# A change to a kernel

A Trainium2 kernel in raw Bass. Each change is traced through the code before it is run; then its result is given, and at the end why.

## The inputs

From the reference program:

~~~python
kernel_name = 'mk_decoder_postln_d2_seqx_r8_8b4b5c'
~~~

The reference program's inputs, by name, type and shape:

~~~text
x: float32 [4, 256, 256]
ctx_2048: float32 [4, 64, 256]
L0_attn_w_attn: float32 [256, 768]
L0_attn_b_attn: float32 [768]
L0_attn_w_proj: float32 [256, 256]
L0_attn_b_proj: float32 [256]
L0_xattn_Wq: float32 [256, 256]
L0_xattn_bq: float32 [256]
L0_xattn_Wk: float32 [256, 256]
L0_xattn_bk: float32 [256]
L0_xattn_Wv: float32 [256, 256]
L0_xattn_bv: float32 [256]
L0_xattn_Wo: float32 [256, 256]
L0_xattn_bo: float32 [256]
L0_ffn_router_w: float32 [256, 64]
L0_ffn_router_bias: float32 [64]
L0_ffn_wg: float32 [64, 256, 64]
L0_ffn_wu: float32 [64, 256, 64]
L0_ffn_wd: float32 [64, 64, 256]
L0_ffn_swg: float32 [2, 256, 256]
L0_ffn_swu: float32 [2, 256, 256]
L0_ffn_swd: float32 [2, 256, 256]
L1_attn_w_qkv: float32 [256, 768]
L1_attn_w_out: float32 [256, 256]
L1_xattn_Wq: float32 [256, 256]
L1_xattn_bq: float32 [256]
L1_xattn_Wkv: float32 [256, 512]
L1_xattn_bkv: float32 [512]
L1_xattn_Wp: float32 [256, 256]
L1_xattn_bp: float32 [256]
L1_ffn_gate_w: float32 [256, 8]
L1_ffn_w0: float32 [8, 256, 512]
L1_ffn_w1: float32 [8, 256, 512]
L1_ffn_wo: float32 [8, 512, 256]
L1_ffn_decoder_segment_ids: int32 [4, 256]
L1_ffn_decoder_positions: int32 [4, 256]
~~~

## The kernel

This version passes the check below. Parts that the changes do not touch are left out, as marked.

~~~python
import concourse.bass as bass
from concourse import mybir
from contextlib import ExitStack
BATCH, SEQ, DIM = 4, 256, 256
CTX = 64
HEADS, HEAD_DIM = 16, 16
TILE = 128
TILES = BATCH * SEQ // TILE
CHUNKS = DIM // TILE
GROUPS = HEADS // 4
SCALE = HEAD_DIM ** -0.5
EPS = 1e-5
RSQRT_SEED = 1597463007.0
# ... lines 14 to 20 left out
        self.experts, self.picks, self.hidden, self.stage = experts, picks, hidden, stage
        self.tiles = BATCH * SEQ * picks // TILE + experts
        assert self.tiles % 4 == 0
        self.hT_banks, self.y_banks = ((6, 4), (7, 5)) if hidden < 128 else ((6, 6), (7, 7))
MOE0, MOE1 = Moe(64, 4, 64, 0), Moe(8, 2, 512, 1)
# ... lines 26 to 31 left out
def decoder_kernel(nc: bass.Bass, t: dict, out: bass.AP, stages: int = 99):
    f32, bf16, f16 = mybir.dt.float32, mybir.dt.bfloat16, mybir.dt.float16
    i32, u32 = mybir.dt.int32, mybir.dt.uint32
    ALU, ACT, AX = mybir.AluOpType, mybir.ActivationFunctionType, mybir.AxisListType
    with ExitStack() as ctx:
# ... lines 37 to 61 left out
        x_res = sb("x_res", [128, TILES, DIM])
# ... lines 63 to 75 left out
        y_acc = sb("y_acc", [128, TILES, DIM])
# ... lines 77 to 81 left out
        spacer = sb("spacer", [128, 1])
        stats = sb("stats", [128, TILES, 6])
        mean_var = sb("mean_var", [128, TILES, 2])
        rs_bits = sb("rs_bits", [128, TILES], i32)
        rs_y, rs_t, rs_v = sb("rs_y", [128, TILES]), sb("rs_t", [128, TILES]), sb("rs_v", [128, TILES])
# ... lines 87 to 108 left out
        work = sb("work", [128, 14340])
# ... lines 110 to 183 left out
        const_loaded, const_ready, x_loaded, ctx_loaded, stored = map(
            sem, ("const_loaded", "const_ready", "x_loaded", "ctx_loaded", "stored"))
# ... lines 186 to 188 left out
        class Signals:
            by_dma = ("sent", "loaded", "stored", "fetched")
            def __init__(self, sems, before=None):
                self.sems = sems
                self.before = before or {n: 0 if n in self.by_dma else 1 for n in sems}
            def __getitem__(self, name):
                return self.sems[name]
            def __call__(self, name, n, buf=None):
                done = self.before[name]
                s = self.sems[name] if buf is None else self.sems[name][buf]
                return s, n + done if done else n
# ... lines 200 to 211 stand in the diff
        SELF1 = CROSS0.after(attention_counts(GROUPS, ("k_psum", "v_psum", "k_ready", "max_ready")))
        CROSS1 = SELF1.after(attention_counts(HEADS, ("shift_ready", "q_ready", "oT_psum")))
# ... lines 214 to 220 stand in the diff
        moe_sems["loaded"] = [sem(f"ffn_loaded{i}") for i in range(4)]
        moe_sems["stored"] = [sem(f"ffn_stored{i}") for i in range(4)]
# ... lines 223 to 234 stand in the diff
        router_w = [sb(f"router_w{m.stage}", [128, CHUNKS, m.experts]) for m in (MOE0, MOE1)]
        router_bias = sb("router_bias", [128, 64])
        QKV1 = Signals({n: sem(f"self1_{n}") for n in ("tok_ready", "qkv_ready", "vT_psum")})
        PARTS1 = Signals({n: sem(f"parts1_{n}") for n in ("psum", "ready")})
        kv1_sems = {n: sem(f"kv1_{n}") for n in ("k_psum", "v_psum", "k_ready", "vq_ready", "vT_psum",
                                                 "v_ready", "zeroed")}
        ctx_sems = {n: sem(f"ctx_{n}") for n in ("T_psum", "T_ready", "k_psum", "v_psum", "k_ready", "v_ready", "zeroed", "step")}
        zeroed, qbias1_ready = sem("zeroed"), sem("qbias1_ready")
        LAST = (None, SELF0, CROSS0, FFN0, SELF1, CROSS1, FFN1)[min(stages, 6)]
        block = ctx.enter_context(nc.Block())
        def batches(eng, before, heads, after):
            before(0)
            with eng.Fori(0, BATCH - 1) as b:
                heads(b, True)
                before(b + 1)
                after(b)
            heads(BATCH - 1, False)
            after(BATCH - 1)
        class Steps:
            def __init__(self, eng, s, turn, steps):
                self.eng, self.s, self.steps, self.n = eng, s, steps, 0
                self.base = turn * steps if steps else 0
            def __call__(self, ins):
                self.n += 1
                ins.then_inc(self.s, 1)
                self.eng.wait_ge(self.s, self.base + self.n)
            def done(self):
                assert self.n == self.steps, self.n
# ... lines 263 to 266 left out
        def _(sp):
            def tile_traffic(sp, moe, S):
                def load(j, u):
                    sp.dma_start(xg[u], sorted_x[moe.stage][bass.ds(j * TILE, TILE), :]).then_inc(S["loaded"][u], 16)
                def turn(j, u, load_next=True, store_last=True):
                    if load_next:
                        sp.wait_ge(*S("t_psum", j + 1))
                        load(j + 4, u)
                    if store_last:
                        v = (u + 1) % 4
                        sp.wait_ge(*S("y_copied", j - 2))
                        sp.dma_start(sorted_y[moe.stage][bass.ds((j - 3) * TILE, TILE), :], y_tile[v])\
                          .then_inc(S["stored"][v], 16)
                sp.wait_ge(*S("sent", 16 * TILES * moe.picks))
# ... lines 281 to 289 left out
            sp.dma_start(const[:], t["const"][:, 0:C_CAUSAL1]).then_inc(const_loaded, 16)
            sp.dma_start(causal_f, t["const"][:, C_CAUSAL1:C_COLS]).then_inc(const_loaded, 16)
            sp.dma_start(x_res[:], t["x"].rearrange("(i p) d -> p i d", p=128)).then_inc(x_loaded, 16)
            def attention_weights(lot):
                for n in W_ATTN:
                    if W_ATTN[n] == lot:
                        sp.dma_start(w_in[n], t[n].rearrange("(c p) n -> p c n", p=128)).then_inc(w_loaded[lot], 16)
                for n in BIAS_COL:
                    if BIAS_COL[n] == lot:
                        sp.dma_start(bias_col[n], t[n]).then_inc(w_loaded[lot], 16)
                for n in BIAS_ROW:
                    if BIAS_ROW[n] == lot:
                        sp.dma_start(bias_row[n], t[n].partition_broadcast(128)).then_inc(w_loaded[lot], 16)
            attention_weights(0)
            sp.dma_start(ctx_tok[:], t["ctx_2048"].rearrange("(i p) d -> p i d", p=128)).then_inc(ctx_loaded, 16)
            attention_weights(1)
            sp.dma_start(router_w[0][:], t["L0_ffn_router_w"].rearrange("(c p) n -> p c n", p=128)).then_inc(router_loaded[0], 16)
            sp.dma_start(router_bias[:], t["L0_ffn_router_bias"].partition_broadcast(128)).then_inc(router_loaded[0], 16)
            sp.dma_start(router_w[1][:], t["L1_ffn_gate_w"].rearrange("(c p) n -> p c n", p=128)).then_inc(router_loaded[1], 16)
            for w, n in ((shared_in[0], "L0_ffn_swg"), (shared_in[1], "L0_ffn_swu"), (shared_out, "L0_ffn_swd")):
                sp.dma_start(w, t[n].rearrange("(c p) n -> p c n", p=128)).then_inc(shared_loaded, 16)
            sp.wait_ge(zeroed, 2)
            for m in (MOE0, MOE1):
                z = sorted_x[m.stage].rearrange("(p r) d -> p r d", p=128)
                for r in range(0, m.tiles, 8):
                    sp.dma_start(z[:, r:r + 8, :], zeros[:].unsqueeze(1).to_broadcast([128, 8, DIM])).then_inc(zero_filled, 16)
# ... lines 316 to 321 left out
            if stages >= 3:
                if stages >= 4:
                    sp.wait_ge(*FFN0("sum_psum", BATCH))
# ... lines 325 to 327 left out
            if stages >= 4:
                sp.wait_ge(*FFN0("y_psum", MOE0.tiles))
                for q in range(4):
                    sp.dma_start(expert_in[:, q * 4096:(q + 1) * 4096], t["expert_in1"][:, q * 4096:(q + 1) * 4096])\
                      .then_inc(expert_loaded[1], 16)
                for q in range(2):
                    sp.dma_start(expert_out[:, q * 4096:(q + 1) * 4096], t["expert_out1"][:, q * 4096:(q + 1) * 4096])\
# ... lines 335 to 343 stand in the diff
            def transposes(dst, src):
                for kc in range(CHUNKS):
                    for i in range(2):
                        last = tr(dst[:, kc * 256 + i * 128:kc * 256 + (i + 1) * 128],
                                  src[:, i, kc * 128:(kc + 1) * 128], ident)
                return last
            def features_out(dst, w, c0, src):
# ... lines 351 to 371 left out
            def project_out(S, b, wo):
                pe.wait_ge(*S("o_ready", (b + 1) * GROUPS))
                transposes(bank[X_BANK], o_tok).then_inc(S["oT_psum"], 1)
                pe.wait_ge(*S("oT_ready", b + 1))
                tokens_out(bank[PROJ_BANK], oT, wo, 0).then_inc(S["proj_psum"], 1)
# ... lines 377 to 379 left out
            def before(b):
# ... lines 381 to 386 left out
            def heads(b, more):
                pe.wait_ge(*S("q_ready", b + 1))
                for i in range(HEADS + 5):
                    if i < HEADS:
                        rr, c, m = head_rows(i)
                        if i % 8 == 0:
                            pe.wait_ge(*S("km_ready", b * CHUNKS + i // 8 + 1))
# ... lines 394 to 400 left out
                    if 2 <= i < HEADS + 2:
# ... lines 402 to 405 left out
                        elif h == 0:
                            pe.wait_ge(*S("y_ready", b))
# ... lines 408 to 411 left out
                    if 3 <= i < HEADS + 3:
                        h = i - 3
                        if h == 0:
                            pe.wait_ge(*S("v_ready", b + 1))
# ... lines 416 to 429 left out
            pe.wait_ge(*SELF0("x_ready", 1))
# ... lines 431 to 440 left out
            pe.wait_ge(ctx_sems["v_ready"], 1)
            S = CROSS0
            def before(b):
                transpose_in(S, b)
                features_out(bank[Q_BANK], w_in["L0_xattn_Wq"], 0, xT).then_inc(S["q_psum"], 1)
            def heads(b, more):
                pe.wait_ge(*S("q_ready", b + 1))
                pe.wait_ge(*S("km_ready", (b + 1) * CHUNKS))
                for i in range(GROUPS + 4):
                    if i < GROUPS:
                        rr, c, _ = head_rows(4 * i)
# ... lines 452 to 457 left out
                    if 2 <= i < GROUPS + 2:
# ... lines 459 to 462 left out
                        elif g == 0:
                            pe.wait_ge(*S("y_ready", b))
# ... lines 465 to 469 left out
                    if 3 <= i < GROUPS + 3:
                        g = i - 3
                        if g == 0:
                            pe.wait_ge(*S("v_ready", b + 1))
# ... lines 474 to 484 left out
            def router(S, moe):
                def before(b):
# ... lines 487 to 497 left out
            def count_tokens(S, moe):
                E = moe.experts
                pe.wait_ge(*S("mask_ready", 1))
# ... lines 501 to 511 left out
            def expert_tiles(S, moe):
                H = moe.hidden
# ... lines 514 to 517 left out
                def experts(row, j, n):
                    src = tile_expert[0:1, row, bass.ds(j, n)]
                    _, v = nc.values_load_multi_w_load_instructions(
                        src, engines=PEe, min_val=0, max_val=(moe.experts - 1) >> row,
                        skip_runtime_bounds_check_because="routing clamps them to the experts there are")
                    return v
                def turn(j, u, e_gu, e_d, first=True, second=True, third=True, fourth=True):
# ... lines 525 to 529 left out
                    if second:
                        a = (u + 1) % 2
                        pe.wait_ge(*S("t_ready", j))
                        for n in range(1 if small else 2):
                            for kc in range(CHUNKS):
                                dst = bank[2 + a + 2 * n][:, 0:(2 * H if small else H)]
# ... lines 536 to 563 left out
                with pe.Fori(1, moe.tiles // 4) as q:
                    j = q * 4
                    _, e = nc.values_load_multi_w_load_instructions(
# ... lines 567 to 583 left out
            def before(b):
# ... lines 585 to 617 left out
            def full_heads(S, b, quantised):
                vv, pT = (v32_b, probsT_b) if quantised else (v32, probsT)
                for i in range(HEADS + 5):
# ... lines 621 to 658 left out
                    if 3 <= i < HEADS + 3:
                        h = i - 3
                        if h == 0 and not quantised:
                            pe.wait_ge(*S("v_ready", b + 1))
# ... lines 663 to 673 left out
            pe.wait_ge(*FFN0("x_ready", 1))
            S = SELF1
            def before(b):
                transpose_in(S, b)
                for n, bk, done in ((1, K_BANK, "k_psum"), (0, Q_BANK, "q_psum"), (2, V_BANK, "v_psum")):
                    if n == 2:
                        pe.wait_ge(*S("o_ready", b * GROUPS))
                    tokens_out(bank[bk], xT, w_in["L1_attn_w_qkv"], n * DIM).then_inc(S[done], 1)
# ... lines 682 to 684 left out
            def after(b):
                pe.wait_ge(*S("oT_ready", b + 1))
                tokens_out(bank[PROJ_BANK], oT, w_in["L1_attn_w_out"], 0).then_inc(S["proj_psum"], 1)
# ... lines 688 to 691 left out
            pe.wait_ge(*SELF1("x_ready", 1))
# ... lines 693 to 710 left out
            pe.wait_ge(kv1_sems["v_ready"], 1)
# ... lines 712 to 715 left out
            def before(b):
# ... lines 717 to 727 left out
            pe.wait_ge(*CROSS1("x_ready", 1))
# ... lines 729 to 734 left out
        def _(act):
            A = nc.scalar.activation
            def rows_in(S, b):
                act.wait_ge(*S("xT_psum", b))
                act.wait_ge(*S("xbo_ready", b))
                A(xb, x_res[:, bass.ds(b * 2, 2), :], ACT.Copy).then_inc(S["xb_ready"], 1)
# ... lines 741 to 749 left out
            def group_out(S, b, g, done):
                act.wait_ge(*S("pv_psum", done))
# ... lines 752 to 754 left out
            def outputs_T(S, b, bias):
                act.wait_ge(*S("oT_psum", b + 1))
                for c in range(CHUNKS):
                    last = A(oT[:, c, :], bank[X_BANK][:, c * 256:(c + 1) * 256], ACT.Identity, bias=bias[:, c:c + 1])
                last.then_inc(S["oT_ready"], 1)
# ... lines 760 to 763 left out
            def before(b):
# ... lines 765 to 770 left out
                last.then_inc(S["v_ready"], 1)
# ... lines 772 to 790 left out
            act.wait_ge(*SELF0("x_ready", 1))
# ... lines 792 to 805 left out
            last.then_inc(ctx_sems["v_ready"], 1)
            S = CROSS0
            def before(b):
                rows_T(S, b)
                query_out(S, b, qbias[1])
            def heads(b, more):
                for g in range(GROUPS + 3):
# ... lines 813 to 815 left out
                    if 2 <= g < GROUPS + 2:
                        act.wait_ge(*S("pT_psum", b * GROUPS + g - 1))
                        if g >= 4:
# ... lines 819 to 824 stand in the diff
            rows_in(S, 0)
            batches(act, before, heads, lambda b: outputs_T(S, b, bias_col["L0_xattn_bv"]))
            if stages == 2:
                return
            def route_exp(S, moe):
                act.wait_ge(*S("exp_in", 1))
                A(expw[:, :, 0:moe.experts], expw[:, :, 0:moe.experts], ACT.Exp).then_inc(S["exp_ready"], 1)
            def expert_tiles(S, moe):
                H = moe.hidden
                def turn(j, u, first=True, second=True, early=False):
# ... lines 835 to 840 left out
                    if second:
                        a = (u + 1) % 2
                        act.wait_ge(*S("gu_psum", j))
                        if not early:
                            act.wait_ge(*S("h_ready", j - 2))
                        A(silu_g[a][:, 0:H], bank[2 + a][:, 0:H], ACT.Silu).then_inc(S["act_ready"], 1)
                for j in range(4):
                    turn(j, j, second=j >= 1, early=j < 2)
                with act.Fori(1, moe.tiles // 4) as q:
# ... lines 850 to 856 stand in the diff
                def before(b):
                    act.wait_ge(*S("xT_psum", b + 1))
# ... lines 859 to 868 stand in the diff
            def before(b):
                act.wait_ge(*S("xT_s_psum", b + 1))
                act.wait_ge(*S("g_psum", b * 4))
                A(xT_s.rearrange("p c n -> p (c n)"), bank[SX_BANK][:], ACT.Copy).then_inc(S["xT_s_ready"], 1)
            def hidden(b, more):
                if more:
# ... lines 875 to 890 left out
            act.wait_ge(*FFN0("x_ready", 1))
            S = SELF1
            def before(b):
# ... lines 894 to 900 left out
            def heads(b, more):
                for h in range(HEADS + 3):
                    if h == 1:
# ... lines 904 to 908 left out
                        last.then_inc(S["v_ready"], 1)
                    if h < HEADS:
# ... lines 911 to 913 left out
                        for i in range(2):
                            last = A(probs[h % 3][:, i * SEQ:(i + 1) * SEQ], bank[S_BANKS[h % 3]][:, i * SEQ:(i + 1) * SEQ],
# ... lines 916 to 921 stand in the diff
            rows_in(S, 0)
            batches(act, before, heads, lambda b: None)
            if stages == 4:
                return
            act.wait_ge(*SELF1("x_ready", 1))
            def parts_out(dst, lot, first, last):
# ... lines 928 to 933 left out
            A(v32_b[:, :, :, 0:HEAD_DIM], bank[Q_BANK][:].rearrange("p (i h d) -> p i h d", i=2, h=HEADS), ACT.Copy)\
                .then_inc(kv1_sems["v_ready"], 1)
            parts_out(k_parts, 0, 0, 4)
            S = CROSS1
            def heads(b, more):
                parts_out(q_parts, b + 1, 0, 4)
                for h in range(HEADS + 3):
# ... lines 941 to 946 left out
                    if h < HEADS:
# ... lines 948 to 950 left out
                        for i in range(2):
                            last = A(probs[h % 3][:, i * SEQ:(i + 1) * SEQ], bank[S_BANKS[h % 3]][:, i * SEQ:(i + 1) * SEQ],
                                     ACT.Exp, bias=shift[:, h, i:i + 1], scale=q_scale[:, i, h:h + 1],
# ... lines 954 to 959 stand in the diff
            def after(b):
                act.wait_ge(*S("oT_psum", b + 1))
                for c in range(CHUNKS):
                    last = A(oT[:, c, :], bank[X_BANK][:, c * 256:(c + 1) * 256], ACT.Copy, scale=v_scale[:, c:c + 1])
                last.then_inc(S["oT_ready"], 1)
            rows_in(S, 0)
            batches(act, lambda b: rows_T(S, b), heads, after)
            if stages == 5:
# ... lines 968 to 974 stand in the diff
        def _(dve):
            V = nc.vector
            def normalise_group(S, b, g, step, summed=False):
# ... lines 978 to 982 left out
                else:
                    step(V.reciprocal(inv, o[:, :, :, HEAD_DIM]))
# ... lines 985 to 1021 stand in the diff
            V.tensor_copy(causal_b[:], const[:, C_CAUSAL:C_CAUSAL + 128]).then_inc(const_ready, 1)
            V.tensor_copy(tri_b[:], const[:, C_TRI:C_TRI + 128])
# ... lines 1024 to 1031 left out
            V.tensor_scalar(qbias[0][:], bias_col["L0_attn_b_attn"][:, 0:2], SCALE, None, ALU.mult).then_inc(const_ready, 1)
            S = SELF0
            def before(b):
                dve.wait_ge(*S("k_psum", b + 1))
                dve.wait_ge(*S("km_ready", b * CHUNKS))
                for c in range(CHUNKS):
                    last = V.tensor_scalar(kT[:, c, :], bank[K_BANK][:, c * 256:(c + 1) * 256],
                                           bias_col["L0_attn_b_attn"][:, 2 + c:3 + c], None, ALU.add)
# ... lines 1040 to 1046 stand in the diff
                        V.tensor_reduce(neg_max[:, h, 0:1], s[:, 0:128], AX.X, ALU.max, negate=True)
                        V.tensor_reduce(neg_max[:, h, 1:2], s[:, 128:384], AX.X, ALU.max, negate=True)\
                            .then_inc(S["max_ready"], 1)
# ... lines 1050 to 1052 left out
                            dve.wait_ge(*S("pv_psum", b * HEADS + h - 3))
                        V.tensor_copy(probsT[h % 2][:, 0:384], bank[PT_BANKS[h % 2]][:, 0:384]).then_inc(S["pT_ready"], 1)
                    if h >= 8 and h % 4 == 0:
# ... lines 1056 to 1063 stand in the diff
            V.tensor_scalar(qbias[1][:], bias_col["L0_xattn_bq"], SCALE, None, ALU.mult).then_inc(qbias1_ready, 1)
            V.memset(v32[:, 0], 0.0).then_inc(ctx_sems["zeroed"], 1)
# ... lines 1066 to 1070 left out
            dve.wait_ge(ctx_sems["v_ready"], 1)
            S = CROSS0
            def before(b):
                for a in range(2):
                    pp = slice(64 * a, 64 * a + 64)
                    last = V.tensor_copy(v32[pp, 0, a::2, 0:HEAD_DIM],
                                         cv[pp, bass.ds(b, 1), :].rearrange("p o (h a d) -> p (o h) a d", a=2, d=HEAD_DIM)[:, :, a, :])
# ... lines 1078 to 1084 stand in the diff
                            dve.wait_ge(*S("pT_psum", b * GROUPS + 1))
                        s = bank[S_BANKS[i % 3]][:].rearrange("p (i m k) -> p i m k", i=2, m=4)
                        m = neg_max[:, 4 * i:4 * i + 4, :].rearrange("p m i -> p i m")
                        step(V.tensor_reduce(m, s, AX.X, ALU.max, negate=True))
                        V.tensor_tensor(probs[i % 3][:].rearrange("p (i m k) -> p i m k", i=2, m=4), s,
                                        m.unsqueeze(3).to_broadcast([128, 2, 4, CTX]), ALU.add)\
                            .then_inc(S["shift_ready"], 1)
                    if i >= 4:
# ... lines 1093 to 1100 stand in the diff
                E, K = moe.experts, moe.picks
                TK = TILES * K
# ... lines 1103 to 1105 left out
                each_pick = lambda x: x.unsqueeze(2).to_broadcast([128, TILES, K, E])
                if moe is MOE0:
# ... lines 1108 to 1120 left out
                with nc.allow_low_precision("the mask is 0 or 1"):
                    V.tensor_reduce(mask_b[:, :, 0:E], oh.rearrange("p (i k) e -> p i e k", k=K), AX.X, ALU.add)\
                        .then_inc(S["mask_ready"], 1)
                beside(1)
                step(V.tensor_reduce(row_t[0], lg, AX.X, ALU.max))
                V.tensor_tensor(ew, lg, row_t[0].unsqueeze(2).to_broadcast([128, TILES, E]), ALU.subtract)\
                    .then_inc(S["exp_in"], 1)
                dve.wait_ge(*S("exp_ready", 1))
# ... lines 1129 to 1135 left out
                dve.wait_ge(*S("rank_psum", 1))
                cnt, tiles, upto, first, _ = [c[:, 0:E] for c in counts]
# ... lines 1138 to 1150 left out
                dve.sem_inc(S["placed"], 1)
# ... lines 1152 to 1154 left out
                V.tensor_scalar(e_diag, ident, e_col[1], None, ALU.mult).then_inc(S["e_ready"], 1)
                beside(3)
                dve.wait_ge(*S("e_psum", 1))
# ... lines 1158 to 1166 left out
                dve.sem_inc(S["routed"], 1)
            def expert_tiles(S, moe):
                H = moe.hidden
                small = moe is MOE0
                def turn(j, u, second=True, third=True, fourth=True, early=0, stored=None):
                    if second:
# ... lines 1173 to 1181 left out
                        else:
                            V.tensor_tensor(hid[a], silu_g[a], bank[4 + a][:], ALU.mult).then_inc(S["h_ready"], 1)
                    if third:
# ... lines 1185 to 1187 left out
                        if small:
                            V.tensor_scalar(hidT[u % 2][:, 0:128], bank[moe.hT_banks[u % 2]][:, 0:128], tile_half[:, bass.ds(j - 2, 1)],
                                            None, ALU.mult).then_inc(S["hT_ready"], 1)
                        else:
                            V.tensor_copy(hidT[u % 2], bank[moe.hT_banks[0]][:]).then_inc(S["hT_ready"], 1)
                    if fourth:
                        v = (u + 1) % 4
                        dve.wait_ge(*S("y_psum", j - 2))
                        if early == 0:
                            dve.wait_ge(*S("stored", (j - 3) // 4 * 16 if stored is None else stored, v))
# ... lines 1198 to 1205 left out
                for u in range(3):
                    turn(moe.tiles + u, u, second=u == 0, third=u <= 1)
            def combine(S, moe, step):
                for n in range(TILES * moe.picks):
                    i, k = n // moe.picks, n % moe.picks
                    dve.wait_ge(*S("fetched", 16 * (n // 8 + 1), n % 8))
                    ins = V.scalar_tensor_tensor(y_acc[:, i, :], y_pick[n % 8], pick_w[:, i, k:k + 1], y_acc[:, i, :],
# ... lines 1213 to 1221 stand in the diff
                    V.tensor_copy(logits[:, bass.ds(b * 2, 2), 0:moe.experts],
                                  bank[K_BANK][:, 0:128].rearrange("p (i e) -> p i e", i=2)[:, :, 0:moe.experts])\
                        .then_inc(S["logit_ready"], 1)
                dve.wait_ge(*S("logit_ready", BATCH))
            S = FFN0
            collect_logits(S, MOE0)
            dve.wait_ge(router_loaded[0], 32)
            step = Steps(dve, steps["ffn0"], 0, None)
# ... lines 1230 to 1242 left out
            route(S, MOE0, step, lambda n: parts[n]())
            summed(1)
            for b in (2, 3):
                hidden(b)
                summed(b)
# ... lines 1248 to 1254 stand in the diff
                for st in range(2):
                    last = V.transpose(dst[st].rearrange("p a j i -> p j a i"),
                                       src[:, st, :].rearrange("p (j d) -> p j d", d=HEAD_DIM).unsqueeze(2)
                                       .to_broadcast([128, HEADS, 2, HEAD_DIM]))
                return last
            def by_head(src, dst, step):
                step(blocks_T(src, dup))
                for st in range(2):
                    last = V.tensor_scalar(dst(st), dup[st][:, 0], parity[:, 0:1], None, ALU.mult)
                step(last)
# ... lines 1265 to 1272 stand in the diff
                                              AX.X, ALU.max, negate=True)
                        if quantised:
                            step(ins)
                            ins = V.tensor_tensor(shift[:, h, :], neg_max[:, h, :], q_scale[:, :, h], ALU.mult)
                        ins.then_inc(S["max_ready"], 1)
                    if 2 <= h < HEADS + 2:
                        if quantised:
                            dve.wait_ge(*S("shift_ready", b * HEADS + h - 1))
                        else:
                            dve.wait_ge(*S("pT_psum", b * HEADS + h - 1))
                        if h >= 4:
                            dve.wait_ge(*S("pv_psum", b * HEADS + h - 3))
                        if quantised:
                            with nc.allow_low_precision("whole numbers up to 255 are exact"):
                                V.tensor_scalar(probsT_b[h % 2], p_shifted[h % 2], ROUND, None, ALU.subtract)\
                                    .then_inc(S["pT_ready"], 1)
                        else:
                            V.tensor_copy(probsT[h % 2], bank[PT_BANKS[h % 2]][:]).then_inc(S["pT_ready"], 1)
                    if h >= 8 and h % 4 == 0:
                        normalise_group(S, b, h // 4 - 2, step, summed=quantised)
# ... lines 1293 to 1298 left out
            def before(b):
                step = Steps(dve, steps["self1_in"], b, 3)
                dve.wait_ge(*QKV1("tok_ready", b * 3 + 1))
                dve.wait_ge(*S("km_ready", b * CHUNKS))
# ... lines 1303 to 1305 left out
                for n, src, dst in ((1, q_tok, dup), (2, v_tok, dup_v)):
                    dve.wait_ge(*QKV1("tok_ready", b * 3 + n + 1))
                    step(blocks_T(src, dst))
                    dve.sem_inc(QKV1["qkv_ready"], 1)
# ... lines 1310 to 1316 stand in the diff
                by_head(o_tok, by_pos(oT), step)
# ... lines 1318 to 1325 stand in the diff
            step = Steps(dve, steps["kv1"], 0, None)
            V.memset(v32_b, 0.0).then_inc(kv1_sems["zeroed"], 1)
            heads_of = lambda x: x.rearrange("p i (h d) -> p i h d", h=HEADS)
            def quantise(x, s, step):
                step(V.tensor_reduce(s, heads_of(x), AX.X, ALU.max, apply_absolute_value=True))
                step(V.tensor_scalar(s, s, 1 / LEVELS, 1e-8, ALU.mult, ALU.max))
# ... lines 1332 to 1343 left out
            rows = k_int.rearrange("p i (h d) -> p (i h) d", h=HEADS)
# ... lines 1345 to 1368 left out
            def before(b):
                step = Steps(dve, steps["cross1_in"], b, 7)
# ... lines 1371 to 1376 left out
                with nc.allow_low_precision("whole numbers up to 127 are exact"):
                    step(V.tensor_scalar(expanded, q_int.rearrange("p i (h d) -> p (i h) d", h=HEADS).unsqueeze(2)
                                         .to_broadcast([128, 2 * HEADS, 4, HEAD_DIM]), ROUND - LEVELS, ROUND,
                                         ALU.max, ALU.subtract))
                dve.sem_inc(S["k_ready"], 1)
# ... lines 1382 to 1392 stand in the diff
            collect_logits(S, MOE1)
            V.tensor_copy(y_acc[:], x_res[:]).then_inc(S["y_init"], 1)
            step = Steps(dve, steps["ffn1"], 0, None)
            route(S, MOE1, step)
# ... lines 1397 to 1403 stand in the diff
            for signals in (SELF0, FFN0, QKV1, PARTS1):
                for n, s in signals.sems.items():
                    if n not in signals.by_dma:
                        pool.sem_inc(s, 1)
            def residual_rows(S, b, bias):
                pool.wait_ge(*S("xb_ready", b + 1))
                pool.wait_ge(*S("y_ready", b))
                P.tensor_tensor(xbo[:], xb[:], bias[:].unsqueeze(1).to_broadcast([128, 2, DIM]), ALU.add)\
                    .then_inc(S["xbo_ready"], 1)
            def masked_keys(S, b, src, n):
                for c in range(CHUNKS):
                    P.tensor_tensor(kTm[:, c, :, 0:n], src(c).to_broadcast([128, 4, n]),
                                    head_mask.unsqueeze(2).to_broadcast([128, 4, n]), ALU.mult)\
                        .then_inc(S["km_ready"], 1)
# ... lines 1418 to 1435 left out
            def send_rows(S, moe):
                pool.wait_ge(*S("placed", 1))
                pool.wait_ge(zero_filled, 16 * (MOE0.tiles + MOE1.tiles) // 8)
                for n in range(TILES * moe.picks):
                    P.indirect_dma_start(out=sorted_x[moe.stage],
                                         out_offset=bass.IndirectOffsetOnAxis(ap=pos[:, n:n + 1], axis=0),
                                         in_=x_res[:, n // moe.picks, :], in_offset=None).then_inc(S["sent"], 16)
            def fetch_outputs(S, moe):
                for v in range(4):
                    pool.wait_ge(*S("stored", 16 * moe.tiles // 4, v))
# ... lines 1446 to 1456 left out
            with pool.Fori(0, BATCH) as b:
                pool.wait_ge(*S("k_ready", b + 1))
                for st in range(2):
# ... lines 1460 to 1464 left out
                    last.then_inc(S["km_ready"], 1)
# ... lines 1466 to 1529 left out
~~~

## The check

Each version is built for the chip and then run in the instruction-level simulator with its race detector on. The run must end, and the outputs must be finite and agree with the reference within bounds. A version can fail by a data race, a semaphore race, a deadlock, NaN or inf, wrong values, a read of memory that it has not written, or a refusal by the build. The simulator fills memory that was never written with NaN and refuses most reads of bytes that still belong to an earlier tile.

## Change 1, to the kernel above

~~~diff
--- before.py
+++ after.py
@@ -200,12 +200,12 @@
             def after(self, counts):
                 return Signals(self.sems, {n: self.before[n] + counts.get(n, 0) for n in self.sems})
         once = ("xb_ready", "xbo_ready", "xT_psum", "xT_ready", "q_psum", "k_psum", "v_psum", "q_ready", "k_ready",
-                "v_ready", "oT_psum", "oT_ready", "proj_psum", "y_ready", "stats_ready")
+                "v_ready", "oT_psum", "oT_ready", "proj_psum", "y_ready")
         per_group = ("ot_ready", "back_psum", "o_ready")
         per_head = ("s_psum", "max_ready", "shift_ready", "p_ready", "pT_psum", "pT_ready", "pv_psum")
         def attention_counts(n, never):
             c = {**{k: BATCH for k in once}, **{k: BATCH * GROUPS for k in per_group}, **{k: BATCH * n for k in per_head},
-                 "km_ready": BATCH * CHUNKS, "x_ready": 1}
+                 "km_ready": BATCH * CHUNKS, "x_ready": 2}
             return {k: v for k, v in c.items() if k not in never}
         SELF0 = Signals({n: sem(f"att_{n}") for n in once + per_group + per_head + ("km_ready", "x_ready")})
         CROSS0 = SELF0.after(attention_counts(HEADS, ("shift_ready",)))
@@ -214,7 +214,7 @@
         per_batch = ("xb_ready", "xT_psum", "xT_ready", "logit_psum", "logit_ready")
         shared_batch = ("xb_s_ready", "xT_s_psum", "xT_s_ready", "y_init", "sum_psum")
         shared = ("g_psum", "silu_ready", "hid_ready")
-        single = ("mask_ready", "exp_in", "exp_ready", "rank_psum", "e_ready", "e_psum", "routed", "x_ready", "stats_ready", "placed")
+        single = ("mask_ready", "exp_in", "exp_ready", "rank_psum", "e_ready", "e_psum", "routed", "x_ready", "placed")
         per_tile = ("t_psum", "t_ready", "gu_psum", "act_ready", "h_ready", "hT_psum", "hT_ready", "y_psum", "y_copied")
         rows0 = TILES * MOE0.picks
         moe_sems = {n: sem(f"ffn_{n}") for n in per_batch + shared_batch + shared + single + per_tile + ("sent", "summed")}
@@ -223,12 +223,12 @@
         moe_sems["fetched"] = [sem(f"ffn_fetched{i}") for i in range(8)]
         FFN0 = Signals(moe_sems)
         FFN1 = FFN0.after({**{n: BATCH for n in per_batch + shared_batch}, **{n: BATCH * SHARED_HIDDEN // 128 for n in shared},
-                           **{n: 1 for n in single}, **{n: MOE0.tiles for n in per_tile},
+                           **{n: 1 for n in single}, "x_ready": 2, **{n: MOE0.tiles for n in per_tile},
                            "sent": 16 * rows0, "summed": rows0, "loaded": 16 * MOE0.tiles // 4,
                            "stored": 16 * MOE0.tiles // 4, "fetched": 16 * rows0 // 8})
         steps = {n: sem(f"{n}_step") for n in (
-            "self0_norm", "cross0_heads", "cross0_norm", "ffn0", "self1_out", "self1_in", "self1_norm", "kv1",
-            "cross1_heads", "cross1_in", "cross1_norm", "ffn1")}
+            "self0_norm", "cross0_heads", "ffn0", "self1_out", "self1_in", "self1_norm", "kv1",
+            "cross1_heads", "cross1_in", "ffn1", "ln", "early_ln")}
         zero_filled, shared_loaded = sem("zero_filled"), sem("shared_loaded")
         expert_loaded = [sem("expert_loaded0"), sem("expert_loaded1")]
         router_loaded = [sem("router_loaded0"), sem("router_loaded1")]
@@ -335,9 +335,12 @@
                       .then_inc(expert_loaded[1], 16)
             if stages >= 6:
                 tile_traffic(sp, MOE1, FFN1)
+            rows_out, early = out.rearrange("(i p) d -> p i d", p=128), TILES - 2
             sp.wait_ge(*LAST("x_ready", 1))
-            sp.dma_start(out.rearrange("(i p) d -> p i d", p=128), x_res[:]).then_inc(stored, 16)
-            sp.wait_ge(stored, 16)
+            sp.dma_start(rows_out[:, 0:early], x_res[:, 0:early]).then_inc(stored, 16)
+            sp.wait_ge(*LAST("x_ready", 2))
+            sp.dma_start(rows_out[:, early:TILES], x_res[:, early:TILES]).then_inc(stored, 16)
+            sp.wait_ge(stored, 32)
         @block.tensor
         def _(pe):
             mm, tr = nc.tensor.matmul, nc.tensor.transpose
@@ -819,6 +822,7 @@
                             act.wait_ge(*S("pv_psum", b * GROUPS + g - 3))
                         A(probsT[g % 2], bank[PT_BANKS[g % 2]][:], ACT.Copy).then_inc(S["pT_ready"], 1)
                     if more and g == 2:
+                        act.wait_ge(*CROSS0("x_ready", 0))
                         rows_in(S, b + 1)
                     if g >= 3:
                         group_out(S, b, g - 3, b * GROUPS + g - 2)
@@ -850,7 +854,7 @@
                     for u in range(4):
                         turn(q * 4 + u, u)
                 turn(moe.tiles, 0, first=False)
-            def router_rows(S):
+            def router_rows(S, prior):
                 def rows(b):
                     act.wait_ge(*S("xT_psum", b))
                     A(xb, x_res[:, bass.ds(b * 2, 2), :], ACT.Copy).then_inc(S["xb_ready"], 1)
@@ -859,10 +863,14 @@
                     act.wait_ge(*S("logit_psum", b))
                     A(xT.rearrange("p c n -> p (c n)"), bank[X_BANK][:], ACT.Copy).then_inc(S["xT_ready"], 1)
                 rows(0)
-                batches(act, before, lambda b, more: rows(b + 1) if more else None, lambda b: None)
+                def next_rows(b, more):
+                    if more:
+                        act.wait_ge(*prior("x_ready", 2))
+                        rows(b + 1)
+                batches(act, before, next_rows, lambda b: None)
             S = FFN0
             act.wait_ge(*CROSS0("x_ready", 1))
-            router_rows(S)
+            router_rows(S, CROSS0)
             def shared_rows(b):
                 act.wait_ge(*S("xT_s_psum", b))
                 A(xb_s, x_res[:, bass.ds(b * 2, 2), :], ACT.Copy).then_inc(S["xb_s_ready"], 1)
@@ -916,6 +924,7 @@
                                      ACT.Exp, bias=neg_max[:, h, i:i + 1])
                         last.then_inc(S["p_ready"], 1)
                     if more and h == 8:
+                        act.wait_ge(*FFN0("x_ready", 2))
                         rows_in(S, b + 1)
                     if h >= 6 and h % 4 == 2:
                         group_out(S, b, h // 4 - 1, b * HEADS + h - 2)
@@ -954,6 +963,7 @@
                                      accum_out=row_sum[:, h, i:i + 1])
                         last.then_inc(S["p_ready"], 1)
                     if more and h == 8:
+                        act.wait_ge(*CROSS1("x_ready", 0))
                         rows_in(S, b + 1)
                     if h >= 6 and h % 4 == 2:
                         group_out(S, b, h // 4 - 1, b * HEADS + h - 2)
@@ -968,7 +978,7 @@
                 return
             S = FFN1
             act.wait_ge(*CROSS1("x_ready", 1))
-            router_rows(S)
+            router_rows(S, CROSS1)
             route_exp(S, MOE1)
             expert_tiles(S, MOE1)
         @block.vector
@@ -985,37 +995,52 @@
                 V.tensor_tensor(o_tok[:, :, g * 64:(g + 1) * 64].rearrange("p i (m d) -> p i m d", m=4),
                                 o[:, :, :, 0:HEAD_DIM], inv.unsqueeze(3).to_broadcast([128, 2, 4, HEAD_DIM]), ALU.mult)\
                     .then_inc(S["o_ready"], 1)
-            def normalise(src, dst, n, step, done):
-                V.memset(spacer[:], 0.0)
-                for i in range(n):
-                    last = V.bn_aggr(mean_var[:, i, :], stats[:, i, :])
-                step(last)
-                v, bits, y, r = rs_v[:, 0:n], rs_bits[:, 0:n], rs_y[:, 0:n], rs_t[:, 0:n]
-                step(V.tensor_scalar(v, mean_var[:, 0:n, 1], EPS, None, ALU.add))
-                step(V.tensor_scalar(bits, v.bitcast(i32), 1, None, ALU.logical_shift_right))
-                step(V.tensor_scalar(y.bitcast(i32), bits, -1.0, RSQRT_SEED, ALU.mult, ALU.add))
-                for _ in range(3):
+            def norm_part(part, tiles, step, done=None):
+                t0, t1 = tiles[0], tiles[-1] + 1
+                v, bits, y, r = rs_v[:, t0:t1], rs_bits[:, t0:t1], rs_y[:, t0:t1], rs_t[:, t0:t1]
+                if part == 0:
+                    for i in tiles:
+                        last = V.bn_stats(stats[:, i, :], y_acc[:, i, :])
+                    step(last)
+                elif part == 1:
+                    V.memset(spacer[:], 0.0)
+                    for i in tiles:
+                        last = V.bn_aggr(mean_var[:, i, :], stats[:, i, :])
+                    step(last)
+                elif part == 2:
+                    step(V.tensor_scalar(v, mean_var[:, t0:t1, 1], EPS, None, ALU.add))
+                    step(V.tensor_scalar(bits, v.bitcast(i32), 1, None, ALU.logical_shift_right))
+                    step(V.tensor_scalar(y.bitcast(i32), bits, -1.0, RSQRT_SEED, ALU.mult, ALU.add))
+                elif part < 6:
                     step(V.tensor_tensor(r, y, y, ALU.mult))
                     step(V.tensor_tensor(r, r, v, ALU.mult))
                     step(V.tensor_scalar(r, r, -0.5, 1.5, ALU.mult, ALU.add))
                     step(V.tensor_tensor(y, y, r, ALU.mult))
-                for i in range(n):
-                    last = V.tensor_scalar(dst(i), src(i), mean_var[:, i, 0:1], rs_y[:, i:i + 1],
-                                           ALU.subtract, ALU.mult)
-                last.then_inc(done, 1)
+                else:
+                    for i in tiles:
+                        last = V.tensor_scalar(x_res[:, i, :], y_acc[:, i, :], mean_var[:, i, 0:1], rs_y[:, i:i + 1],
+                                               ALU.subtract, ALU.mult)
+                    if done is None:
+                        step(last)
+                    else:
+                        last.then_inc(done, 1)
+            def normalise(tiles, step, done=None):
+                for part in range(7):
+                    norm_part(part, tiles, step, done)
+            EARLY, LATE = tuple(range(TILES - 2)), (TILES - 2, TILES - 1)
+            def early_norm(S, h, step):
+                if h == 2:
+                    dve.wait_ge(*S("y_ready", BATCH - 1))
+                if 2 <= h < 9:
+                    norm_part(h - 2, EARLY, step, S["x_ready"])
+            def late_norm(S, stage):
+                dve.wait_ge(*S("y_ready", BATCH))
+                normalise(LATE, Steps(dve, steps["ln"], stage, 17), S["x_ready"])
             def add_rows(S, b):
                 dve.wait_ge(*S("proj_psum", b + 1))
                 dve.wait_ge(*S("xbo_ready", b + 1))
                 V.tensor_tensor(y_acc[:, bass.ds(b * 2, 2), :], bank[PROJ_BANK][:].rearrange("p (i d) -> p i d", i=2),
                                 xbo, ALU.add).then_inc(S["y_ready"], 1)
-            def layernorm_all(S, step):
-                if S in (FFN0, FFN1):
-                    dve.wait_ge(*S("stats_ready", 1))
-                else:
-                    for i in range(TILES):
-                        last = V.bn_stats(stats[:, i, :], y_acc[:, i, :])
-                    step(last)
-                normalise(lambda i: y_acc[:, i, :], lambda i: x_res[:, i, :], TILES, step, S["x_ready"])
             dve.wait_ge(const_loaded, 32)
             V.tensor_copy(ident_b[:], ident).then_inc(const_ready, 1)
             V.tensor_copy(ident_h[:], ident).then_inc(const_ready, 1)
@@ -1040,7 +1065,10 @@
                 last.then_inc(S["k_ready"], 1)
             def heads(b, more):
                 step = Steps(dve, steps["self0_norm"], b, GROUPS)
+                early = Steps(dve, steps["early_ln"], 0, 17)
                 for h in range(HEADS + 5):
+                    if not more:
+                        early_norm(S, h, early)
                     if h < HEADS:
                         dve.wait_ge(*S("s_psum", b * HEADS + h + 1))
                         s = bank[S_BANKS[h % 3]]
@@ -1056,8 +1084,7 @@
                         normalise_group(S, b, h // 4 - 2, step)
                 step.done()
             batches(dve, before, heads, lambda b: add_rows(S, b))
-            dve.wait_ge(*S("y_ready", BATCH))
-            layernorm_all(S, Steps(dve, steps["self0_norm"], 1, BATCH * GROUPS))
+            late_norm(S, 0)
             if stages == 1:
                 return
             dve.wait_ge(w_loaded[1], LOADS[1])
@@ -1078,7 +1105,10 @@
                 last.then_inc(S["v_ready"], 1)
             def heads(b, more):
                 step = Steps(dve, steps["cross0_heads"], b, 2 * GROUPS)
+                early = Steps(dve, steps["early_ln"], 1, 17)
                 for i in range(GROUPS + 4):
+                    if not more:
+                        early_norm(S, i + 2, early)
                     if i < GROUPS:
                         dve.wait_ge(*S("s_psum", b * GROUPS + i + 1))
                         if i == 3:
@@ -1093,8 +1123,7 @@
                         normalise_group(S, b, i - 4, step)
                 step.done()
             batches(dve, before, heads, lambda b: add_rows(S, b))
-            dve.wait_ge(*S("y_ready", BATCH))
-            layernorm_all(S, Steps(dve, steps["cross0_norm"], 0, None))
+            late_norm(S, 1)
             if stages == 2:
                 return
             def route(S, moe, step, beside=lambda n: None):
@@ -1213,9 +1242,8 @@
                                                  ALU.mult, ALU.add)
                     ins.then_inc(S["summed"], 1)
                     dve.wait_ge(*S("summed", n + 1))
-                    if k == moe.picks - 1:
-                        last = V.bn_stats(stats[:, i, :], y_acc[:, i, :])
-                last.then_inc(S["stats_ready"], 1)
+                    if n % (2 * moe.picks) == 2 * moe.picks - 1:
+                        normalise((i - 1, i), step, S["x_ready"] if i >= TILES - 3 else None)
             def collect_logits(S, moe):
                 with dve.Fori(0, BATCH) as b:
                     dve.wait_ge(*S("logit_psum", b + 1))
@@ -1248,7 +1276,6 @@
             expert_tiles(S, MOE0)
             dve.wait_ge(*S("y_init", BATCH))
             combine(S, MOE0, step)
-            layernorm_all(S, step)
             if stages == 3:
                 return
             def blocks_T(src, dst):
@@ -1265,8 +1292,11 @@
                 for st in range(2):
                     last = V.scalar_tensor_tensor(dst(st), dup[st][:, 1], parity[:, 1:2], dst(st), ALU.mult, ALU.add)
                 step(last)
-            def full_heads(S, b, step, quantised):
+            def full_heads(S, b, step, quantised, more):
+                early = Steps(dve, steps["early_ln"], 3 if quantised else 2, 17)
                 for h in range(HEADS + 5):
+                    if not more:
+                        early_norm(S, h, early)
                     if h < HEADS:
                         dve.wait_ge(*S("s_psum", b * HEADS + h + 1))
                         ins = V.tensor_reduce(neg_max[:, h, :], bank[S_BANKS[h % 3]][:].rearrange("p (i k) -> p i k", i=2),
@@ -1310,7 +1340,7 @@
                 step.done()
             def heads(b, more):
                 step = Steps(dve, steps["self1_norm"], b, GROUPS)
-                full_heads(S, b, step, False)
+                full_heads(S, b, step, False, more)
                 step.done()
                 dve.wait_ge(*S("o_ready", (b + 1) * GROUPS))
                 step = Steps(dve, steps["self1_out"], b, 3)
@@ -1318,8 +1348,7 @@
                 dve.sem_inc(S["oT_ready"], 1)
                 step.done()
             batches(dve, before, heads, lambda b: add_rows(S, b))
-            dve.wait_ge(*S("y_ready", BATCH))
-            layernorm_all(S, Steps(dve, steps["self1_norm"], 1, BATCH * GROUPS))
+            late_norm(S, 2)
             if stages == 4:
                 return
             S = CROSS1
@@ -1382,11 +1411,10 @@
                 step.done()
             def heads(b, more):
                 step = Steps(dve, steps["cross1_heads"], b, HEADS + GROUPS)
-                full_heads(S, b, step, True)
+                full_heads(S, b, step, True, more)
                 step.done()
             batches(dve, before, heads, lambda b: add_rows(S, b))
-            dve.wait_ge(*S("y_ready", BATCH))
-            layernorm_all(S, Steps(dve, steps["cross1_norm"], 0, None))
+            late_norm(S, 3)
             if stages == 5:
                 return
             S = FFN1
@@ -1397,7 +1425,6 @@
             expert_tiles(S, MOE1)
             dve.wait_ge(*S("y_init", 1))
             combine(S, MOE1, step)
-            layernorm_all(S, step)
         @block.gpsimd
         def _(pool):
             P = nc.gpsimd
~~~

### Trace

1. The hunks, in order.
- Signals: `stats_ready` goes, and attention `x_ready` counts 2 per stage.
- FFN0 `single` loses `stats_ready`; FFN1's baseline gets `"x_ready": 2`; step semaphores `ln` and `early_ln` replace `cross0_norm` and `cross1_norm`.
- SP stores `x_res` tiles 0..5, then 6..7, with `stored` waited at 32.
- ACT: `x_ready` waits before `rows_in(S, b + 1)` in CROSS0, SELF1 and CROSS1; `router_rows(S, prior)` waits for `prior("x_ready", 2)` before batches 1..3.
- DVE: `norm_part`, `normalise`, `early_norm` (tiles 0..5, inside the last batch's heads) and `late_norm` (tiles 6, 7). They touch `stats`, `mean_var`, `rs_*`, `y_acc`, `x_res`.
- `combine` normalises each pair of tiles; `full_heads` takes `more`; the `layernorm_all` calls go.

2. Step counts. Part 0 gives 1 step, part 1 gives 1, part 2 gives 3, parts 3 to 5 give 4 each, and part 6 with `done` gives none: 17. `Steps(dve, steps["early_ln"], turn, 17)` uses turns 0, 1, 2, 3 and `late_norm` uses stages 0 to 3, so the bases are 0, 17, 34, 51. Looped trips with `more` true emit nothing. In CROSS0, `i + 2` runs 2..9, so parts 0..6 fall at i = 0..6. All seven parts are issued.

3. Values of `x_ready`. Pool adds 1 at the start. SELF0 reaches 2 and 3, CROSS0 4 and 5, SELF1 6 and 7, CROSS1 8 and 9. `CROSS0("x_ready", 0)` is 3 and `CROSS1("x_ready", 0)` is 7, each the full previous stage. In the FFN1 dict, the later `"x_ready": 2` overrides the 1, so the FFN runs 2, 3 and then 4, 5. The counts agree. Only DVE increments after the start.

4. Early norm data. `dve.wait_ge(*S("y_ready", BATCH - 1))` covers `add_rows` for b = 0, 1, 2, hence `y_acc` tiles 0..5. `add_rows(3)` writes tiles 6, 7. Can the write of `x_res` 0..5 overtake ACT's read? ACT's `rows_in` for b ≤ 2 gives `xb_ready`, Pool gives `xbo_ready`, and `add_rows` waits for it before `y_ready` 3. `rows_in(S, 3)` reads tiles 6, 7 only. Closed. The `rs_*` and `mean_var` slices 0:6 and 6:8 are disjoint, and dependent DVE operations have waits through `step`.

5. `combine`. With picks 4, n % 8 == 7 gives i = 1, 3, 5, 7; with picks 2, n % 4 == 3 gives the same. `i >= TILES - 3` holds at 5 and 7: two increments. Pairs 1 and 3 end in `step(last)`, so the first increment really means tiles 0..5. Earlier indirect reads of `x_res` are behind `sent`, then the loads, the stores, and `fetched`. SP's final split matches, and 32 is the full total of two DMAs, so no intermediate count is relied upon.

6. Deadlock? ACT's new waits in CROSS0 need `late_norm(S, 0)`, which DVE issues before CROSS0 and which needs only DVE's own `y_ready` and steps. SELF1's wait needs FFN0's second increment, issued before DVE's SELF1. `prior("x_ready", 2)` needs `add_rows(3)`, fed by PE and Pool work of the previous stage. No cycle shows.

7. PSUM at stage ends. `pe.wait_ge(*SELF0("x_ready", 1))` formerly implied that `add_rows(3)` had read PROJ_BANK; now the value 2 comes during heads(3). Does the next PE work write that bank? The skill page on PSUM makes a same-bank, same-quadrant PE write against a DVE read a collision. The bank constants and lines 431-440 and 693-710 are left out. For the router, logits go to K_BANK. `before(b + 1)` fills K_BANK before `project_out(b)` writes PROJ_BANK, and `project_out` waits only for `o_ready` and `oT_ready`, neither of which covers DVE's `k_ready`. So passing code suggests K_BANK differs from PROJ_BANK. The ctx and kv1 banks stay undecided.

8. The other users covered by the old `x_ready`: `xb`. Its readers are PE (transposes) and Pool: `P.tensor_tensor(xbo[:], xb[:], ...)`. `rows_in` waits for both `xT_psum` and `xbo_ready` before overwriting `xb`. The router's `rows(b)` waits only for `S("xT_psum", b)`, then runs `A(xb, x_res[...])`. For b = 0, that FFN wait is a baseline value and says nothing about Pool's reading of batch 3.

9. What protected `rows(0)` before? `CROSS0("x_ready", 1)` came after `y_ready` 4, and `add_rows(3)` waits for `xbo_ready` 4, so Pool had finished with `xb`. Now the first `x_ready` follows `y_ready` 3 only, hence `xbo_ready` 3. The new `prior("x_ready", 2)` wait stands before `rows(b + 1)`, after `rows(0)` has already been issued.

10. Does another chain order Pool's batch-3 read before that write? ACT's preceding work is `outputs_T(3)`, after `oT_psum`, after `o_ready`; DVE's heads and PE's `project_out(3)` nowhere wait for `xbo_ready` 4. Only `add_rows(3)` does. A possible chain is `km_ready` if Pool runs `residual_rows(S, 3)` before the masked keys of batch 3. The CROSS0 and CROSS1 Pool loops are left out. The one printed loop start has `pool.wait_ge(*S("k_ready", b + 1))` directly after the `Fori`, with `km_ready` incremented before any residual work, which would leave the residual read uncovered. Whether CROSS0 or CROSS1 share this order is not printed.

11. At the other stage changes, `rows_in(S, 0)` waits for `S("xbo_ready", 0)`, the baseline containing the whole previous stage, so CROSS0 and CROSS1 are safe. SELF1 follows FFN0, whose `xb` use ends long before. The hole is confined to CROSS0 to FFN0 and CROSS1 to FFN1. In time, Pool's read normally ends far ahead, so values would likely be right; a detector that goes by ordering would still object.

12. Weighing. Counts, steps, tile splits and values hold. The weakest access is ACT's router `rows(0)` write of `xb` against Pool's batch-3 read: the only printed ordering was the full `x_ready`, and it is now released before `add_rows(3)`. Behind it stands the PROJ_BANK read at the ctx and kv1 starts. Both are data races if met, and the first depends on the unprinted Pool order. The forecast is a data race on `xb`, most likely at the CROSS0 to FFN0 change, with real room for a pass.

Verdict before the run: it fails with a data race (chance of passing: 42 in 100).

### Result

The version failed with a data race.

~~~text
RaceCondition: Single-core race (core 0)
WRITE(work) without proper synchronization with prior op READ(work) which is Pool instruction #32, but this WRITE is only synchronized with Pool instructions through #31.
Prior Instruction I-7765 :  PL TensorTensor wait:S[att_y_ready]>=R[Pool_tmp_7762] out=[dt.float32@work_set+512:[[14340, 128], [1, 512]]] in=[dt.float32@work_set:[[14340, 128], [1, 512]], dt.float32@w_region_set+4364:[[7700, 128], [0, 2], [1, 256]]] op=AluOpType.add  update:S[att_xbo_ready]++1
Current Instruction I-4034 : ACT Activation wait:S[ffn_xT_psum]>=1 out=[dt.float32@work_set:[[14340, 128], [1, 512]]] in=[dt.float32@x_res_set:[[2048, 128], [1, 512]], 0, 1, 0] func=ActivationFunctionType.Copy  update:S[ffn_xb_ready]++1
~~~

## Trying a fix

Steps 8 to 10 found this: ACT's `rows(0)` (I-4034, `ffn_xb_ready`) overwrites `xb` without being ordered after Pool's fourth residual read (I-7765, Pool #32; ordered through #31). A wait for `xbo_ready` 4 is missing. Step 7's PROJ_BANK doubt at the kv1 start is closed too.

~~~diff
--- before.py
+++ after.py
@@ -693,5 +693,5 @@
                 return
             pe.wait_ge(w_loaded[3], LOADS[3])
-            pe.wait_ge(*SELF1("x_ready", 1))
+            pe.wait_ge(*SELF1("x_ready", 2))
             Wkv = w_in["L1_xattn_Wkv"]
             tokens_out(bank[K_BANK], ctxT, Wkv, 0).then_inc(kv1_sems["k_psum"], 1)
@@ -863,4 +863,5 @@
                     act.wait_ge(*S("logit_psum", b))
                     A(xT.rearrange("p c n -> p (c n)"), bank[X_BANK][:], ACT.Copy).then_inc(S["xT_ready"], 1)
+                act.wait_ge(*prior("xbo_ready", BATCH))
                 rows(0)
                 def next_rows(b, more):
~~~

The fourth `xbo_ready` increment follows Pool's last read of `xb`, so the write is ordered at both router starts. Pool needs only ACT's earlier `xb_ready` and DVE's `y_ready` 3, so no cycle appears. PE at kv1 waits for `add_rows(3)`, whose projection PE has already issued. The main risk is a left-out user of the first `x_ready`, such as Pool's FFN0 start or an SP load over the bias rows. A pass is somewhat likelier than not. Chance of passing: 66 in 100.

The patched version passed the check.

The run confirms the wait for `xbo_ready`, which cures the fault; the patched version was not run on a chip. "PROJ_BANK doubt at the kv1 start is closed too" guessed at left-out bank lines, and no run tested that hunk alone. It adds more order than needed: `y_ready` 4 would cover `add_rows(3)`, while `x_ready` 2 also gives up PE's overlap with SELF1's `late_norm`. `pe.wait_ge(*SELF0("x_ready", 1))` was left as it was, and the patched run reported no fault at the ctx start.

## Why change 1 failed

The rule is that the write that reuses a buffer must be ordered after the completion of the last read of its old contents; the race message shows that this order was missing. In the passing kernel the wait on `CROSS0("x_ready", 1)` held it through `y_ready` 4 and `add_rows(3)`.

The Trainium skill's architecture page calls unsynchronised access by parallel engines a real hazard, so a chip has it too. Corruption is likely rare there (not run), as 17 waited steps follow `y_ready` 3.

The trace in hindsight. The forecast of a data race on `xb` at the CROSS0 to FFN0 change was right, and steps 8 to 10 decided it. Recounted: 17 steps per early or late norm; `x_ready` 2 to 9 over the attention stages and 2 to 5 over the FFN stages; pairs ending at i = 1, 3, 5, 7. Step 10 left the unprinted CROSS0 Pool order open; the message shows that the residual read was uncovered. Step 7 rests on left-out banks and bodies. The failing run got past the ctx start without a report, and the patched version orders the kv1 start anew, so its pass does not show whether that start was at fault. The CROSS1 to FFN1 hole of step 11 was not reached by the failing run; the patched version closes it through `prior`.

To carry over. When a completion semaphore is split so that its first increment comes earlier, list every access that leaned on the old single increment, whether it reads new data or overwrites old data, and check that it is still ordered after the accesses on every engine that it must follow.
